# A change to a kernel

A Trainium2 kernel in raw Bass for eight cores. Each change is traced through the code before it is run; then its result is given, and at the end why.

## The inputs

From the reference program:

~~~python
kernel_name = 'mk_seq_postln_d1_jaxref_1024_1702a1'
def setup_inputs(seed: int = 0):
    np.random.seed(seed)
    _w = jnp.asarray
    def _L0_attn_setup():
        import jax, jax.numpy as jnp
        import numpy as np
        NUM_HEADS = 16
        key = jax.random.key(seed)
        ks = jax.random.split(key, 5)
        B, L, D = (2, 2048, 1024)
        x = jax.random.normal(ks[0], (B, L, D), dtype=jnp.float32)
        s = 1.0 / np.sqrt(D)
        Wqkv_w = jax.random.normal(ks[1], (3 * D, D), dtype=jnp.float32) * s
        Wqkv_b = jax.random.normal(ks[2], (3 * D,), dtype=jnp.float32) * 0.01
        out_w = jax.random.normal(ks[3], (D, D), dtype=jnp.float32) * s
        out_b = jax.random.normal(ks[4], (D,), dtype=jnp.float32) * 0.01
        return {'x': x, 'Wqkv_w': Wqkv_w, 'Wqkv_b': Wqkv_b, 'out_w': out_w, 'out_b': out_b}
    _L0_attn_in = _L0_attn_setup()
    def _L0_ffn_setup():
        import jax, jax.numpy as jnp
        import numpy as np
        DIM = 1024
        HIDDEN = 3072
        SCALE = 1.0 / 127.0
        def _dequant(w_int, dtype):
            return w_int.astype(dtype) * jnp.asarray(SCALE, dtype)
        key = jax.random.key(seed)
        k_x, k_g, k_u, k_d = jax.random.split(key, 4)
        x = jax.random.normal(k_x, (4, 2048, DIM), dtype=jnp.float32)
        w_gate = jax.random.randint(k_g, (HIDDEN, DIM), -127, 128, dtype=jnp.int32)
        w_up = jax.random.randint(k_u, (HIDDEN, DIM), -127, 128, dtype=jnp.int32)
        w_down = jax.random.randint(k_d, (DIM, HIDDEN), -127, 128, dtype=jnp.int32)
        return {'x': x, 'w_gate': w_gate, 'w_up': w_up, 'w_down': w_down}
    _L0_ffn_in = _L0_ffn_setup()
    _d = {
        "L0_attn_x": _L0_attn_in["x"],
        "L0_attn_Wqkv_w": _L0_attn_in["Wqkv_w"],
        "L0_attn_Wqkv_b": _L0_attn_in["Wqkv_b"],
        "L0_attn_out_w": _L0_attn_in["out_w"],
        "L0_attn_out_b": _L0_attn_in["out_b"],
        "L0_ffn_w_gate": _L0_ffn_in["w_gate"],
        "L0_ffn_w_up": _L0_ffn_in["w_up"],
        "L0_ffn_w_down": _L0_ffn_in["w_down"],
    }
    _x0 = _d["L0_attn_x"]
    _d["L0_attn_x"] = jax.random.normal(jax.random.fold_in(jax.random.key(seed), 1), (16, 2048, 1024), dtype=_x0.dtype)
    del _x0
    return _d
~~~

## The kernel

This version passes the check below.

~~~python
import contextlib
import numpy as np
import concourse.bass as bass
import concourse.mybir as mybir
from concourse.bass_utils import run_bass_kernel_spmd
F32 = mybir.dt.float32
BF16 = mybir.dt.bfloat16
I32 = mybir.dt.int32
AF = mybir.ActivationFunctionType
ALU = mybir.AluOpType
P = 128
D = 1024
DC = D // P
H3 = 3072
H3C = H3 // P
HEADS = 16
L = 2048
SEQS = 2
CHUNKS = SEQS * L // P
TILES = CHUNKS // 4
SCALE_K = 0.125
SQ = 1.0 / 127.0
EPS = 1e-5
SC, YO, ST, TR = 2, 4, 6, 7
SEMAPHORES = (
    "const", "cols", "vb", "ob", "wo0", "wo1", "xf0", "xf1", "xr0", "xr1", "tm0", "tm1", "fm0", "fm1",
    "wqk0", "wqk1", "wqk2", "wqk3", "wqk4", "wqk5", "wqk6", "wqk7", "wv0", "wv1",
    "cv2", "cv3", "cv4", "cv5", "cvd",
    "pair0", "pair1", "pair2", "pair3", "pair4", "pair5",
    "wd0", "wd1", "wd2", "wd3", "wd4", "wd5", "wd6",
    "lf0", "lf1", "lt0", "lt1", "lt2", "lt3", "out0", "out1", "out2",
    "proj", "kev", "qev", "vev", "kscale", "sc", "mask", "y", "yev", "S", "Sev", "kT", "ktev",
    "op", "xob", "res", "sq", "mean", "var", "sqrt", "rstd", "ln", "x1T", "x1ev",
    "g", "u", "silu", "h", "dn",
)
def at_slot(h):
    return 8 * (h // 8) + 4 * (h % 2) + (h % 8) // 2
def s_evacs(G):
    return G - G // 16
def gu_bank(f, hc):
    if f == 0 and hc < 12:
        return 0
    return 4 * (f % 2) + 2 * (hc % 2)
def dn_bank(f, cc):
    side = f % 2 if cc >= 2 else 1 - f % 2
    return 4 * side + 2 * (cc % 2)
WD_LOADS = [(0, 4), (4, 8), (8, 12), (12, 16), (16, 19), (19, 21), (21, 24)]
WD_OF = [i for i, (a, b) in enumerate(WD_LOADS) for _ in range(a, b)]
def build_core_program():
    nc = bass.Bass("TRN2", target_bir_lowering=False, dynamic_dma_scratch_size=8192)
    x_h = nc.dram_tensor("x", [SEQS * L, D], F32, kind="ExternalInput").ap()
    xT_h = nc.dram_tensor("xT", [TILES, P, DC, 512], F32, kind="ExternalInput").ap()
    wqk_h = nc.dram_tensor("wqk", [8, P, DC * 256], F32, kind="ExternalInput").ap()
    wv_h = nc.dram_tensor("wv", [2, P, DC * 512], F32, kind="ExternalInput").ap()
    cols_h = nc.dram_tensor("cols", [P, 16], F32, kind="ExternalInput").ap()
    vb_h = nc.dram_tensor("vb", [1, D], F32, kind="ExternalInput").ap()
    wo_h = nc.dram_tensor("wo", [2, P, DC * 512], F32, kind="ExternalInput").ap()
    ob_h = nc.dram_tensor("ob", [1, D], F32, kind="ExternalInput").ap()
    wgu_h = nc.dram_tensor("wgu", [6, P, 8192], I32, kind="ExternalInput").ap()
    wd_h = nc.dram_tensor("wd", [P, H3C * D], I32, kind="ExternalInput").ap()
    out_h = nc.dram_tensor("out", [SEQS * L, D], F32, kind="ExternalOutput").ap()
    wgu_scr = nc.dram_tensor("wgu_scr", [4, P, 8192], BF16, kind="Internal").ap()
    wd_scr = nc.dram_tensor("wd_scr", [P, H3C * D], BF16, kind="Internal").ap()
    x1t_scr = nc.dram_tensor("x1t_scr", [CHUNKS, P, D], BF16, kind="Internal").ap()
    x1f_scr = nc.dram_tensor("x1f_scr", [CHUNKS, P, D], BF16, kind="Internal").ap()
    probe = nc.alloc_sbuf_tensor("_base_probe", [P, 4], F32)
    top = [nc.lookup_mloc(probe).addr]
    def put(name, shape, dtype, offset):
        return nc.alloc_sbuf_tensor_at(name, shape, dtype, offset=offset)
    def at(name, shape, dtype):
        o = (top[0] + 63) // 64 * 64
        n = 1
        for s in shape[1:]:
            n *= s
        top[0] = o + n * mybir.dt.size(dtype)
        return put(name, shape, dtype, o), o
    wqk, base = at("wqk_bf", [P, 8, DC, 256], BF16)
    wv, _ = at("wv_bf", [P, 2, DC, 512], BF16)
    pairs = [None, None]
    pairs += [put("wgu%d" % j, [P, 2, DC, 512], BF16, base + 16384 * (j - 2)) for j in (2, 3, 4)]
    pairs[0], _ = at("wgu0", [P, 2, DC, 512], BF16)
    pairs[1], _ = at("wgu1", [P, 2, DC, 512], BF16)
    wo, base = at("wo_bf", [P, 2, DC, 512], BF16)
    pairs.append(put("wgu5", [P, 2, DC, 512], BF16, base))
    qk0, h_base = at("qk0", [P, 16, 512], BF16)
    v0, _ = at("v0", [P, 4, D], BF16)
    h_fm = put("h_fm", [P, H3C, 512], BF16, h_base)
    v1, wd_base = at("v1", [P, 4, D], BF16)
    qk1, _ = at("qk1", [P, 16, 512], BF16)
    at_sb, _ = at("at_sb", [P, 2, HEADS, P], BF16)
    k_tm, _ = at("k_tm", [P, 2, D], BF16)
    y_fm, _ = at("y_fm", [P, DC, P], BF16)
    x1f, _ = at("x1f", [P, 2, D], BF16)
    S_sb, _ = at("S_sb", [P, 512], BF16)
    vb_bc, _ = at("vb_bc", [P, D], BF16)
    ob_bc, _ = at("ob_bc", [P, D], BF16)
    top[0] = wd_base + H3C * D * 2
    wd = put("wd_bf", [P, H3C, D], BF16, wd_base)
    qk, v = (qk0, qk1), (v0, v1)
    x_fm, base = at("x_fm", [P, 2, DC, 512], BF16)
    x1_fm = put("x1_fm", [P, 2, 4, DC, P], BF16, base)
    h1f, _ = at("h1f", [P, 3, D], F32)
    xr, base = at("xr", [P, 2, D], F32)
    x1_in = put("x1_in", [P, 4, D], BF16, base)
    x1_tm, _ = at("x1_tm", [P, 2, D], BF16)
    silu_s, _ = at("silu_s", [P, 2, 512], BF16)
    sqs, _ = at("sqs", [P, D], BF16)
    ident, _ = at("ident", [P, P], BF16)
    mask, _ = at("mask", [P, P], BF16)
    cols, _ = at("cols_sb", [P, 16], F32)
    ones, _ = at("ones", [1, P], BF16)
    zeros, _ = at("zeros", [1, 512], BF16)
    eps, _ = at("eps", [P, 1], F32)
    stats, _ = at("stats", [P, 3, 8], F32)
    assert top[0] <= 229376, top[0]
    ps = nc.alloc_psum_tensor("ps", [P, 8, 512], F32)
    tr = ps[:, TR, :].bitcast(BF16)
    mask8 = mask[:].unsqueeze(1).to_broadcast([P, 8, P])
    def two(b):
        return ps[:, b:b + 2, :].rearrange("p a n -> p (a n)")
    with contextlib.ExitStack() as ctx:
        sem = {n: ctx.enter_context(nc.semaphore(n)) for n in SEMAPHORES}
        block = ctx.enter_context(nc.Block())
        @block.tensor
        def _(e):
            def projection(T, idx):
                b = idx % 2
                if idx == 0:
                    e.wait_ge(sem["xf%d" % (T % 2)], 16 * (T // 2 + 1))
                if T > 0 and idx < 2:
                    e.wait_ge(sem["vev"], 8 * T - 1 + idx)
                if idx < 16:
                    i = idx // 2
                    oc = i if b else 8 + i
                    if idx >= 2:
                        e.wait_ge(sem["qev" if b else "kev"], 8 * T + i)
                    if T == 0 and i % 2 == 0:
                        e.wait_ge(sem["wqk%d" % (oc // 2)], 16)
                    for kc in range(DC):
                        ins = e.matmul(ps[:, b, :], wqk[:, oc // 2, kc, (oc % 2) * P:(oc % 2 + 1) * P],
                                       x_fm[:, T % 2, kc, :], start=(kc == 0), stop=(kc == DC - 1))
                else:
                    s, n2 = (idx - 16) // 2, idx % 2
                    if idx < 18:
                        e.wait_ge(sem["qev" if b else "kev"], 8 * T + 8)
                        if T == 0:
                            e.wait_ge(sem["wv%d" % n2], 16)
                    else:
                        e.wait_ge(sem["vev"], 8 * T + idx - 17)
                    for kc in range(DC):
                        ins = e.matmul(ps[:, b, :], x_fm[:, T % 2, kc, s * P:(s + 1) * P],
                                       wv[:, n2, kc, :], start=(kc == 0), stop=(kc == DC - 1))
                ins.then_inc(sem["proj"], 1)
            def gate(f, hc):
                n = 24 * f + hc
                b = gu_bank(f, hc)
                if hc == 0:
                    e.wait_ge(sem["lf%d" % (f % 2)], 16 * (f // 2 + 1))
                if f == 0 and hc % 4 == 0:
                    e.wait_ge(sem["pair%d" % (hc // 4)], 16)
                if f == 0 and hc == 0:
                    e.wait_ge(sem["vev"], 8 * TILES - 1)
                elif f == 0 and hc <= 12:
                    e.wait_ge(sem["silu"], hc)
                elif f == 0 and hc == 13:
                    e.wait_ge(sem["mask"], 2 * CHUNKS)
                elif hc < 2:
                    e.wait_ge(sem["res"], CHUNKS + 4 * (f - 1) + hc + 1)
                else:
                    e.wait_ge(sem["silu"], n - 1)
                for kc in range(DC):
                    ins = e.matmul(ps[:, b, :], pairs[hc // 4][:, 0, kc, (hc % 4) * P:(hc % 4 + 1) * P],
                                   x1_fm[:, f % 2, :, kc, :], start=(kc == 0), stop=(kc == DC - 1))
                ins.then_inc(sem["g"], 1)
            def up(f, hc):
                n = 24 * f + hc
                b = gu_bank(f, hc) + 1
                if f == 0 and hc == 0:
                    e.wait_ge(sem["vev"], 8 * TILES)
                elif f == 0 and hc <= 12:
                    e.wait_ge(sem["h"], hc)
                elif hc >= 2 and not (f == 0 and hc == 13):
                    e.wait_ge(sem["h"], n - 1)
                for kc in range(DC):
                    ins = e.matmul(ps[:, b, :], pairs[hc // 4][:, 1, kc, (hc % 4) * P:(hc % 4 + 1) * P],
                                   x1_fm[:, f % 2, :, kc, :], start=(kc == 0), stop=(kc == DC - 1))
                ins.then_inc(sem["u"], 1)
            def fill(G, k):
                T, idx = G // 4, 6 * (G % 4) + k
                if T < TILES - 1:
                    projection(T + 1, idx)
                elif idx % 2 == 0:
                    gate(0, idx // 2)
                else:
                    up(0, idx // 2)
            def scores(G, half):
                T, c = G // 4, G % 4
                if c == 0 and half == 0:
                    e.wait_ge(sem["kev"], 8 * T + 8)
                    e.wait_ge(sem["qev"], 8 * T + 8)
                if 2 * G + half > 0:
                    e.wait_ge(sem["mask"], 2 * G + half)
                for h in range(8 * half, 8 * half + 8):
                    r0, q = 64 * (h % 2), (h % 8) // 2
                    ins = e.matmul(ps[:, SC + h % 2, q * P:(q + 1) * P],
                                   qk[T % 2][r0:r0 + 64, 8 + h // 2, c * P:(c + 1) * P],
                                   qk[T % 2][r0:r0 + 64, h // 2, c * P:(c + 1) * P],
                                   start=(q == 0), stop=(q == 3), skip_group_check=True)
                ins.then_inc(sem["sc"], 1)
            def attend(G):
                T, c, g = G // 4, G % 4, G % 16
                e.wait_ge(sem["mask"], 2 * G + 2)
                e.wait_ge(sem["vev"], 8 * T + 2 * c + 2)
                if G > 0:
                    e.wait_ge(sem["res"], G)
                for h in range(HEADS):
                    r0, pair = 64 * (h % 2), h // 2
                    ins = e.matmul(ps[r0:r0 + 64, YO + pair // 4, (pair % 4) * P:(pair % 4 + 1) * P],
                                   v[T % 2][:, c, h * 64:(h + 1) * 64], at_sb[:, G % 2, at_slot(h), :],
                                   start=(pair % 4 == 0), stop=(g == 0), skip_group_check=True)
                if g > 0:
                    e.wait_ge(sem["Sev"], s_evacs(G))
                    for h in range(HEADS):
                        r0, pair = 64 * (h % 2), h // 2
                        ins = e.matmul(ps[r0:r0 + 64, YO + pair // 4, (pair % 4) * P:(pair % 4 + 1) * P],
                                       S_sb[r0:r0 + 64, pair * 64:(pair + 1) * 64],
                                       qk[T % 2][r0:r0 + 64, pair, c * P:(c + 1) * P],
                                       start=False, stop=True, skip_group_check=True)
                ins.then_inc(sem["y"], 1)
            def update_state(G):
                T, c, g = G // 4, G % 4, G % 16
                if g == 15:
                    return
                e.wait_ge(sem["ktev"], G + 1)
                if g == 0:
                    if G > 0:
                        e.wait_ge(sem["Sev"], s_evacs(G - 1))
                    e.matmul(ps[:, ST, :], ones[0:1, :], zeros[0:1, :], start=True, stop=True,
                             skip_group_check=True)
                for h in range(HEADS):
                    r0, pair = 64 * (h % 2), h // 2
                    ins = e.matmul(ps[r0:r0 + 64, ST, pair * 64:(pair + 1) * 64],
                                   k_tm[:, G % 2, h * 64:(h + 1) * 64], v[T % 2][:, c, h * 64:(h + 1) * 64],
                                   start=False, stop=(g == 14), skip_group_check=True)
                ins.then_inc(sem["S"], 1)
            def out_projection(G):
                e.wait_ge(sem["yev"], G + 1)
                for n2 in range(2):
                    if G == 0:
                        e.wait_ge(sem["wo%d" % n2], 16)
                    for kc in range(DC):
                        ins = e.matmul(ps[:, YO + n2, :], y_fm[:, kc, :], wo[:, n2, kc, :],
                                       start=(kc == 0), stop=(kc == DC - 1))
                ins.then_inc(sem["op"], 1)
            def k_transposes(G):
                T, c = G // 4, G % 4
                if c == 0:
                    e.wait_ge(sem["kev"], 8 * T + 8)
                if G > 2:
                    e.wait_ge(sem["x1ev"], G - 2)
                for fc in range(DC):
                    ins = e.transpose(tr[:, fc * P:(fc + 1) * P], qk[T % 2][:, 8 + fc, c * P:(c + 1) * P], ident[:])
                ins.then_inc(sem["kT"], 1)
            def x1_transposes(G):
                e.wait_ge(sem["ln"], G + 1)
                e.wait_ge(sem["ktev"], min(G + 3, CHUNKS))
                if G > 0:
                    e.wait_ge(sem["x1ev"], G)
                for fc in range(DC):
                    ins = e.transpose(tr[:, fc * P:(fc + 1) * P], x1_tm[:, G % 2, fc * P:(fc + 1) * P], ident[:])
                ins.then_inc(sem["x1T"], 1)
            def down(f, cc):
                b = dn_bank(f, cc)
                n = CHUNKS + 4 * f + cc
                if cc >= 2:
                    e.wait_ge(sem["h"], 24 * f + 21 + cc)
                elif f > 0:
                    e.wait_ge(sem["res"], n - 1)
                elif cc == 0:
                    e.wait_ge(sem["res"], CHUNKS)
                else:
                    e.wait_ge(sem["x1ev"], CHUNKS)
                    e.wait_ge(sem["Sev"], s_evacs(CHUNKS - 1))
                for hc in range(H3C):
                    if cc == 0:
                        e.wait_ge(sem["h"], 24 * f + hc + 1)
                        if f == 0:
                            e.wait_ge(sem["wd%d" % WD_OF[hc]], 16)
                    for n2 in range(2):
                        ins = e.matmul(ps[:, b + n2, :], h_fm[:, hc, cc * P:(cc + 1) * P],
                                       wd[:, hc, n2 * 512:(n2 + 1) * 512],
                                       start=(hc == 0), stop=(hc == H3C - 1))
                ins.then_inc(sem["dn"], 1)
            e.wait_ge(sem["const"], 7)
            for idx in range(24):
                projection(0, idx)
                if idx == 18:
                    scores(0, 0)
                if idx == 20:
                    scores(0, 1)
                if idx == 22:
                    k_transposes(0)
            for G in range(CHUNKS):
                more = G + 1 < CHUNKS
                if more:
                    scores(G + 1, 0)
                fill(G, 0)
                attend(G)
                update_state(G)
                fill(G, 1)
                if more:
                    scores(G + 1, 1)
                fill(G, 2)
                if more:
                    k_transposes(G + 1)
                fill(G, 3)
                out_projection(G)
                fill(G, 4)
                if G > 0:
                    x1_transposes(G - 1)
                fill(G, 5)
            for hc in range(12, H3C):
                gate(0, hc)
                up(0, hc)
                if hc == 13:
                    x1_transposes(CHUNKS - 1)
            for f in range(TILES):
                for hc in range(H3C if f else 0):
                    gate(f, hc)
                    up(f, hc)
                for cc in range(4):
                    down(f, cc)
        @block.vector
        def _(e):
            def q_evacuation(T, i):
                e.wait_ge(sem["proj"], 24 * T + 2 * i + 2)
                e.tensor_scalar(qk[T % 2][:, i, :], ps[:, 1, :], 1.0, cols[:, i:i + 1],
                                ALU.mult, ALU.add).then_inc(sem["qev"], 1)
            def v_evacuation(T, j):
                e.wait_ge(sem["proj"], 24 * T + 16 + j + 1)
                s, n2 = j // 2, j % 2
                e.tensor_tensor(v[T % 2][:, s, n2 * 512:(n2 + 1) * 512], ps[:, n2, :],
                                vb_bc[:, n2 * 512:(n2 + 1) * 512], ALU.add).then_inc(sem["vev"], 1)
            def hidden(f, hc):
                n = 24 * f + hc
                e.wait_ge(sem["silu"], n + 1)
                e.wait_ge(sem["u"], n + 1)
                e.tensor_tensor(h_fm[:, hc, :], silu_s[:, n % 2, :], ps[:, gu_bank(f, hc) + 1, :],
                                ALU.mult).then_inc(sem["h"], 1)
            def fill(G, k):
                T, idx = G // 4, 6 * (G % 4) + k
                if T == TILES - 1:
                    if idx % 2:
                        hidden(0, idx // 2)
                elif idx >= 16:
                    v_evacuation(T + 1, idx - 16)
                elif idx % 2:
                    q_evacuation(T + 1, idx // 2)
            def causal(G, half):
                e.wait_ge(sem["sc"], 2 * G + half + 1)
                e.tensor_tensor(at_sb[:, G % 2, 8 * half:8 * half + 8, :],
                                ps[:, SC:SC + 2, :].rearrange("p a (b q) -> p (a b) q", q=P),
                                mask8, ALU.mult).then_inc(sem["mask"], 1)
            def residual(G):
                e.wait_ge(sem["op"], G + 1)
                e.wait_ge(sem["xob"], G + 1)
                if G > 2:
                    e.wait_ge(sem["ln"], G - 2)
                e.scalar_tensor_tensor(h1f[:, G % 3, :], two(YO), 1.0, xr[:, G % 2, :], ALU.mult, ALU.add,
                                       accum_out=stats[:, G % 3, 0:1]).then_inc(sem["res"], 1)
            def residual2(f, cc):
                n = CHUNKS + 4 * f + cc
                q = 4 * f + cc
                e.wait_ge(sem["dn"], q + 1)
                e.wait_ge(sem["lt%d" % cc], 16 * (f + 1))
                if q > 2:
                    e.wait_ge(sem["out%d" % (n % 3)], 16 * (q // 3))
                else:
                    e.wait_ge(sem["ln"], n - 2)
                e.scalar_tensor_tensor(h1f[:, n % 3, :], two(dn_bank(f, cc)), SQ * SQ, x1_in[:, cc, :],
                                       ALU.mult, ALU.add,
                                       accum_out=stats[:, n % 3, 0:1]).then_inc(sem["res"], 1)
            def moments(n):
                st = stats[:, n % 3, :]
                e.wait_ge(sem["res"], n + 1)
                e.tensor_scalar_mul(st[:, 2:3], st[:, 0:1], -1.0 / (D * D)).then_inc(sem["mean"], 1)
                e.tensor_scalar_mul(st[:, 3:4], st[:, 0:1], -1.0 / D).then_inc(sem["mean"], 1)
                e.wait_ge(sem["mean"], 2 * n + 2)
                e.wait_ge(sem["sq"], n + 1)
                e.scalar_tensor_tensor(st[:, 4:5], st[:, 0:1], st[:, 2:3], st[:, 1:2],
                                       ALU.mult, ALU.add).then_inc(sem["var"], 1)
            def reciprocal(n):
                e.wait_ge(sem["sqrt"], n + 1)
                e.reciprocal(stats[:, n % 3, 6:7], stats[:, n % 3, 5:6]).then_inc(sem["rstd"], 1)
            def x1_evacuation(G):
                e.wait_ge(sem["x1T"], G + 1)
                if G > 1:
                    e.wait_ge(sem["fm%d" % (G % 2)], 16 * (G // 2))
                e.tensor_copy(x1f[:, G % 2, :], tr).then_inc(sem["x1ev"], 1)
            e.wait_ge(sem["cols"], 16)
            e.tensor_scalar_mul(cols[:, 8:16], cols[:, 8:16], SCALE_K).then_inc(sem["kscale"], 1)
            e.wait_ge(sem["const"], 7)
            for idx in range(24):
                if idx == 16:
                    e.wait_ge(sem["vb"], 16)
                if idx >= 16:
                    v_evacuation(0, idx - 16)
                elif idx % 2:
                    q_evacuation(0, idx // 2)
                if idx == 18:
                    causal(0, 0)
                if idx == 20:
                    causal(0, 1)
            for G in range(CHUNKS):
                more = G + 1 < CHUNKS
                if more:
                    causal(G + 1, 0)
                fill(G, 0)
                fill(G, 1)
                if more:
                    causal(G + 1, 1)
                fill(G, 2)
                fill(G, 3)
                residual(G)
                fill(G, 4)
                moments(G)
                if G > 0:
                    x1_evacuation(G - 1)
                reciprocal(G)
                fill(G, 5)
            for f in range(TILES):
                for hc in range(0 if f else 12, H3C):
                    hidden(f, hc)
                    if f == 0 and hc == 13:
                        x1_evacuation(CHUNKS - 1)
                    if f > 0 and hc == 1:
                        reciprocal(CHUNKS + 4 * f - 1)
                for cc in range(4):
                    residual2(f, cc)
                    moments(CHUNKS + 4 * f + cc)
                    if cc < 3 or f == TILES - 1:
                        reciprocal(CHUNKS + 4 * f + cc)
        @block.scalar
        def _(e):
            def k_evacuation(T, i):
                e.wait_ge(sem["proj"], 24 * T + 2 * i + 1)
                e.activation(qk[T % 2][:, 8 + i, :], ps[:, 0, :], AF.Identity, bias=cols[:, 8 + i:9 + i],
                             scale=SCALE_K).then_inc(sem["kev"], 1)
            def silu(f, hc):
                n = 24 * f + hc
                e.wait_ge(sem["g"], n + 1)
                if n > 1:
                    e.wait_ge(sem["h"], n - 1)
                e.activation(silu_s[:, n % 2, :], ps[:, gu_bank(f, hc), :], AF.Silu,
                             scale=SQ).then_inc(sem["silu"], 1)
            def fill(G, k):
                T, idx = G // 4, 6 * (G % 4) + k
                if idx % 2 == 0:
                    if T == TILES - 1:
                        silu(0, idx // 2)
                    elif idx < 16:
                        k_evacuation(T + 1, idx // 2)
            def square(n):
                e.wait_ge(sem["res"], n + 1)
                e.activation(sqs[:], h1f[:, n % 3, :], AF.Square, scale=1.0 / 32.0,
                             accum_out=stats[:, n % 3, 1:2]).then_inc(sem["sq"], 1)
            def root(n):
                e.wait_ge(sem["var"], n + 1)
                e.activation(stats[:, n % 3, 5:6], stats[:, n % 3, 4:5], AF.Sqrt,
                             bias=eps[:]).then_inc(sem["sqrt"], 1)
            def k_tokens(G):
                e.wait_ge(sem["kT"], G + 1)
                e.activation(k_tm[:, G % 2, :], tr, AF.Copy).then_inc(sem["ktev"], 1)
            e.wait_ge(sem["kscale"], 1)
            e.wait_ge(sem["const"], 7)
            for idx in range(0, 16, 2):
                k_evacuation(0, idx // 2)
            k_tokens(0)
            for G in range(CHUNKS):
                fill(G, 0)
                e.wait_ge(sem["y"], G + 1)
                e.activation(y_fm[:].rearrange("p a n -> p (a n)"), two(YO), AF.Copy).then_inc(sem["yev"], 1)
                if (G + 1) % 16 > 0:
                    e.wait_ge(sem["S"], s_evacs(G + 1))
                    e.activation(S_sb[:], ps[:, ST, :], AF.Copy).then_inc(sem["Sev"], 1)
                fill(G, 2)
                if G + 1 < CHUNKS:
                    k_tokens(G + 1)
                fill(G, 4)
                square(G)
                root(G)
            for f in range(TILES):
                for hc in range(0 if f else 12, H3C):
                    silu(f, hc)
                    if f > 0 and hc == 1:
                        root(CHUNKS + 4 * f - 1)
                for cc in range(4):
                    square(CHUNKS + 4 * f + cc)
                    if cc < 3 or f == TILES - 1:
                        root(CHUNKS + 4 * f + cc)
        @block.gpsimd
        def _(e):
            def load_x_fm(T):
                if T > 1:
                    e.wait_ge(sem["proj"], 24 * (T - 1))
                e.dma_start(out=x_fm[:, T % 2, :, :], in_=xT_h[T],
                            max_dma_last_dim=8192).then_inc(sem["xf%d" % (T % 2)], 16)
            def convert(k):
                if k < 16:
                    c = slice((k % 4) * 2048, (k % 4 + 1) * 2048)
                    e.dma_start(out=wgu_scr[k // 4][:, c], in_=wgu_h[2 + k // 4][:, c],
                                max_dma_last_dim=8192).then_inc(sem["cv%d" % (2 + k // 4)], 16)
                elif k < 28:
                    c = slice((k - 16) * 2048, (k - 15) * 2048)
                    e.dma_start(out=wd_scr[:, c], in_=wd_h[:, c],
                                max_dma_last_dim=8192).then_inc(sem["cvd"], 16)
            def add_bias(G):
                e.wait_ge(sem["xr%d" % (G % 2)], 16 * (G // 2 + 1))
                e.tensor_tensor(xr[:, G % 2, :], xr[:, G % 2, :], ob_bc[:], ALU.add).then_inc(sem["xob"], 1)
            def normalise(n, dest):
                st = stats[:, n % 3, :]
                e.wait_ge(sem["rstd"], n + 1)
                e.tensor_scalar(dest, h1f[:, n % 3, :], st[:, 3:4], st[:, 6:7],
                                ALU.add, ALU.mult).then_inc(sem["ln"], 1)
            def load_wqk(i):
                e.dma_start(out=wqk[:, i, :, :], in_=wqk_h[i],
                            max_dma_last_dim=8192).then_inc(sem["wqk%d" % i], 16)
            load_x_fm(0)
            load_wqk(4)
            load_wqk(0)
            load_wqk(5)
            e.memset(ident[:], 0.0).then_inc(sem["const"], 1)
            e.wait_ge(sem["const"], 1)
            e.affine_select(out=ident[:], in_=ident[:], compare_op=ALU.not_equal, fill=1.0, base=0,
                            pattern=[[-1, P]], channel_multiplier=1).then_inc(sem["const"], 1)
            e.memset(mask[:], 1.0).then_inc(sem["const"], 1)
            e.wait_ge(sem["const"], 3)
            e.affine_select(out=mask[:], in_=mask[:], compare_op=ALU.is_ge, fill=0.0, base=0,
                            pattern=[[1, P]], channel_multiplier=-1).then_inc(sem["const"], 1)
            e.memset(ones[:], 1.0).then_inc(sem["const"], 1)
            e.memset(zeros[:], 0.0).then_inc(sem["const"], 1)
            e.memset(eps[:], EPS).then_inc(sem["const"], 1)
            for i in (1, 6, 2, 7, 3):
                load_wqk(i)
            e.dma_start(out=vb_bc[:], in_=vb_h.partition_broadcast(P)).then_inc(sem["vb"], 16)
            for n2 in range(2):
                e.dma_start(out=wv[:, n2, :, :], in_=wv_h[n2],
                            max_dma_last_dim=8192).then_inc(sem["wv%d" % n2], 16)
            load_x_fm(1)
            e.dma_start(out=ob_bc[:], in_=ob_h.partition_broadcast(P)).then_inc(sem["ob"], 16)
            for n2 in range(2):
                e.dma_start(out=wo[:, n2, :, :], in_=wo_h[n2],
                            max_dma_last_dim=8192).then_inc(sem["wo%d" % n2], 16)
            e.wait_ge(sem["ob"], 16)
            add_bias(0)
            for G in range(CHUNKS):
                T = G // 4
                if G + 1 < CHUNKS:
                    add_bias(G + 1)
                if G % 4 == 0 and T + 2 < TILES:
                    load_x_fm(T + 2)
                if G in (1, 2):
                    e.dma_start(out=pairs[G - 1][:].rearrange("p a b c -> p (a b c)"), in_=wgu_h[G - 1],
                                max_dma_last_dim=8192).then_inc(sem["pair%d" % (G - 1)], 16)
                if G >= 3:
                    convert(2 * (G - 3))
                    convert(2 * (G - 3) + 1)
                if G > 1:
                    e.wait_ge(sem["tm%d" % (G % 2)], 16 * (G // 2))
                    e.wait_ge(sem["x1T"], G - 1)
                normalise(G, x1_tm[:, G % 2, :])
            for n in range(CHUNKS, 2 * CHUNKS):
                normalise(n, h1f[:, n % 3, :])
        @block.sync
        def _(e):
            def load_xr(G):
                if G > 1:
                    e.wait_ge(sem["res"], G - 1)
                e.dma_start(out=xr[:, G % 2, :], in_=x_h[G * P:(G + 1) * P, :]).then_inc(sem["xr%d" % (G % 2)], 16)
            def store_x1(G):
                e.wait_ge(sem["ln"], G + 1)
                e.dma_start(out=x1t_scr[G], in_=x1_tm[:, G % 2, :]).then_inc(sem["tm%d" % (G % 2)], 16)
            def store_x1f(G):
                e.wait_ge(sem["x1ev"], G + 1)
                e.dma_start(out=x1f_scr[G], in_=x1f[:, G % 2, :]).then_inc(sem["fm%d" % (G % 2)], 16)
            def load_x1f(f):
                e.wait_ge(sem["fm0"], 16 * (2 * f + 2))
                e.wait_ge(sem["fm1"], 16 * (2 * f + 2))
                if f < 2:
                    e.wait_ge(sem["proj"], 24 * (TILES - 1 + f))
                else:
                    e.wait_ge(sem["u"], 24 * (f - 1))
                e.dma_start(out=x1_fm[:, f % 2, :, :, :].rearrange("p s k t -> p s (k t)"),
                            in_=x1f_scr[4 * f:4 * f + 4].rearrange("s p n -> p s n"),
                            ).then_inc(sem["lf%d" % (f % 2)], 16)
            def load_x1(f, cc):
                n = CHUNKS + 4 * f + cc
                e.wait_ge(sem["tm%d" % (cc % 2)], 16 * (2 * f + cc // 2 + 1))
                if f > 0:
                    e.wait_ge(sem["res"], n - 3)
                e.dma_start(out=x1_in[:, cc, :], in_=x1t_scr[4 * f + cc]).then_inc(sem["lt%d" % cc], 16)
            def load_pair(j):
                e.wait_ge(sem["cv%d" % j], 64)
                e.dma_start(out=pairs[j][:].rearrange("p a b c -> p (a b c)"),
                            in_=wgu_scr[j - 2]).then_inc(sem["pair%d" % j], 16)
            def load_wd(i):
                a, b = WD_LOADS[i]
                e.dma_start(out=wd[:, a:b, :].rearrange("p a n -> p (a n)"),
                            in_=wd_scr[:, a * D:b * D]).then_inc(sem["wd%d" % i], 16)
            def store_out(q):
                n = CHUNKS + q
                e.wait_ge(sem["ln"], n + 1)
                e.dma_start(out=out_h[q * P:(q + 1) * P, :], in_=h1f[:, n % 3, :]).then_inc(sem["out%d" % (n % 3)], 16)
            e.dma_start(out=cols[:], in_=cols_h).then_inc(sem["cols"], 16)
            e.wait_ge(sem["wv1"], 16)
            load_xr(0)
            load_xr(1)
            for G in range(CHUNKS):
                if G == CHUNKS - 6:
                    load_x1f(0)
                if G == CHUNKS - 4:
                    e.wait_ge(sem["proj"], 24 * TILES)
                    load_pair(2)
                    load_pair(3)
                    load_pair(4)
                    load_x1f(1)
                if G + 2 < CHUNKS:
                    load_xr(G + 2)
                store_x1(G)
                if G > 0:
                    store_x1f(G - 1)
            e.wait_ge(sem["op"], CHUNKS)
            e.wait_ge(sem["xob"], CHUNKS)
            load_pair(5)
            e.wait_ge(sem["cvd"], 16 * 12)
            for i in (6, 0, 1, 2, 3, 4):
                load_wd(i)
            e.wait_ge(sem["res"], CHUNKS)
            for cc in range(4):
                load_x1(0, cc)
            store_x1f(CHUNKS - 1)
            e.wait_ge(sem["fm0"], 16 * CHUNKS // 2)
            e.wait_ge(sem["fm1"], 16 * CHUNKS // 2)
            load_wd(5)
            for f in range(TILES):
                if f > 0 and f + 1 < TILES:
                    load_x1f(f + 1)
                for cc in range(4):
                    if f + 1 < TILES:
                        load_x1(f + 1, cc)
                    store_out(4 * f + cc)
            e.wait_ge(sem["out0"], 16 * 11)
            e.wait_ge(sem["out1"], 16 * 10)
            e.wait_ge(sem["out2"], 16 * 11)
    return nc
_NC_CACHE = {}
def kernel(L0_attn_x, L0_attn_Wqkv_w, L0_attn_Wqkv_b, L0_attn_out_w,
           L0_attn_out_b, L0_ffn_w_gate, L0_ffn_w_up, L0_ffn_w_down):
    x = np.ascontiguousarray(np.asarray(L0_attn_x, dtype=np.float32))
    wqkv = np.asarray(L0_attn_Wqkv_w, np.float32)
    bias = np.asarray(L0_attn_Wqkv_b, np.float32)
    wqk = np.ascontiguousarray(wqkv[:2 * D].reshape(8, 256, DC, P).transpose(0, 3, 2, 1)).reshape(8, P, DC * 256)
    wv = np.ascontiguousarray(wqkv[2 * D:].reshape(2, 512, DC, P).transpose(0, 3, 2, 1)).reshape(2, P, DC * 512)
    cols = np.ascontiguousarray(bias[:2 * D].reshape(16, P).T)
    vb = np.ascontiguousarray(bias[2 * D:].reshape(1, D))
    wo = np.ascontiguousarray(np.asarray(L0_attn_out_w, np.float32).reshape(2, 512, DC, P)
                              .transpose(0, 3, 2, 1)).reshape(2, P, DC * 512)
    ob = np.ascontiguousarray(np.asarray(L0_attn_out_b, np.float32).reshape(1, D))
    gu = np.stack([np.asarray(L0_ffn_w_gate, np.int32), np.asarray(L0_ffn_w_up, np.int32)])
    wgu = np.ascontiguousarray(gu.reshape(2, 6, 512, DC, P).transpose(1, 4, 0, 3, 2)).reshape(6, P, 8192)
    wd = np.ascontiguousarray(np.asarray(L0_ffn_w_down, np.int32).reshape(D, H3C, P)
                              .transpose(2, 1, 0)).reshape(P, H3C * D)
    if "nc" not in _NC_CACHE:
        _NC_CACHE["nc"] = build_core_program()
    nc = _NC_CACHE["nc"]
    in_maps = []
    for core in range(8):
        xc = x[2 * core:2 * core + 2].reshape(SEQS * L, D)
        xT = np.ascontiguousarray(xc.reshape(TILES, 512, DC, P).transpose(0, 3, 2, 1))
        in_maps.append({
            "x": np.ascontiguousarray(xc), "xT": xT, "wqk": wqk, "wv": wv, "cols": cols, "vb": vb,
            "wo": wo, "ob": ob, "wgu": wgu, "wd": wd,
        })
    res = run_bass_kernel_spmd(nc, in_maps, core_ids=list(range(8)))
    return np.concatenate([r["out"].reshape(SEQS, L, D) for r in res.results], axis=0)
~~~

## The check

Each version is built for the chip and then run in the instruction-level simulator with its race detector on. The run must end, and the outputs must be finite and agree with the reference within bounds. A version can fail by a data race, a semaphore race, a deadlock, NaN or inf, wrong values, a read of memory that it has not written, or a refusal by the build. The simulator fills memory that was never written with NaN and refuses most reads of bytes that still belong to an earlier tile. The race detector takes semaphore waits and drains, with what follows from them, as order. Queue order serves between TensorE's matmuls and transposes, except in the row-tile case below; on another engine it does not order a compute instruction's write after an earlier compute instruction's read, whatever the distance. It also counts as data races, when nothing orders them, two engines on one PSUM bank and 32-partition quadrant, reads included; two matmuls from different row tiles of one tiling mode into one bank and quadrant; and two Pool instructions in which different Q7 cores both read or both write the same 16 partitions, the cores being counted from each operand's start partition. A wait on an engine's compute instruction covers its earlier compute instructions. Most reads of SBUF or PSUM bytes last written under another tensor's name are refused, padding included.

## Change 1, to the kernel above

~~~diff
--- before.py
+++ after.py
@@ -23,20 +23,24 @@
 EPS = 1e-5
 SC, YO, ST, TR = 2, 4, 6, 7
 SEMAPHORES = (
-    "const", "cols", "vb", "ob", "wo0", "wo1", "xf0", "xf1", "xr0", "xr1", "tm0", "tm1", "fm0", "fm1",
+    "const", "cols", "vb", "ob", "wo0", "wo1", "xf0", "xf1", "xr0", "xr1", "ks0", "ks1", "kt0", "kt1", "tm0", "tm1", "fm0", "fm1",
     "wqk0", "wqk1", "wqk2", "wqk3", "wqk4", "wqk5", "wqk6", "wqk7", "wv0", "wv1",
     "cv2", "cv3", "cv4", "cv5", "cvd",
     "pair0", "pair1", "pair2", "pair3", "pair4", "pair5",
     "wd0", "wd1", "wd2", "wd3", "wd4", "wd5", "wd6",
     "lf0", "lf1", "lt0", "lt1", "lt2", "lt3", "out0", "out1", "out2",
-    "proj", "kev", "qev", "vev", "kscale", "sc", "mask", "y", "yev", "S", "Sev", "kT", "ktev",
-    "op", "xob", "res", "sq", "mean", "var", "sqrt", "rstd", "ln", "x1T", "x1ev",
+    "proj", "kev", "qev", "vev", "kscale", "sc", "mask", "y", "yev", "S", "Sev", "kT", "ktev", "kz",
+    "op", "xob", "res", "sq", "mean", "var", "sqrt", "rstd", "ln", "x1y",
     "g", "u", "silu", "h", "dn",
 )
 def at_slot(h):
     return 8 * (h // 8) + 4 * (h % 2) + (h % 8) // 2
 def s_evacs(G):
     return G - G // 16
+def k_turned(t):
+    return t - 1 - (t + 1) // 16
+def k_loads(t):
+    return t // 2 - (t % 2) * ((t + 1) // 16)
 def gu_bank(f, hc):
     if f == 0 and hc < 12:
         return 0
@@ -62,7 +66,8 @@
     wgu_scr = nc.dram_tensor("wgu_scr", [4, P, 8192], BF16, kind="Internal").ap()
     wd_scr = nc.dram_tensor("wd_scr", [P, H3C * D], BF16, kind="Internal").ap()
     x1t_scr = nc.dram_tensor("x1t_scr", [CHUNKS, P, D], BF16, kind="Internal").ap()
-    x1f_scr = nc.dram_tensor("x1f_scr", [CHUNKS, P, D], BF16, kind="Internal").ap()
+    x1y_scr = nc.dram_tensor("x1y_scr", [CHUNKS * 4, 32, 4, 256], BF16, kind="Internal").ap()
+    kz_scr = nc.dram_tensor("kz_scr", [2, 4, 32, 4, 256], BF16, kind="Internal").ap()
     probe = nc.alloc_sbuf_tensor("_base_probe", [P, 4], F32)
     top = [nc.lookup_mloc(probe).addr]
     def put(name, shape, dtype, offset):
@@ -89,8 +94,10 @@
     qk1, _ = at("qk1", [P, 16, 512], BF16)
     at_sb, _ = at("at_sb", [P, 2, HEADS, P], BF16)
     k_tm, _ = at("k_tm", [P, 2, D], BF16)
+    kl, _ = at("kl", [P, 2, 4, 256], BF16)
+    kz, _ = at("kz", [P, 2, D], BF16)
     y_fm, _ = at("y_fm", [P, DC, P], BF16)
-    x1f, _ = at("x1f", [P, 2, D], BF16)
+    x1y, _ = at("x1y", [P, 2, D], BF16)
     S_sb, _ = at("S_sb", [P, 512], BF16)
     vb_bc, _ = at("vb_bc", [P, D], BF16)
     ob_bc, _ = at("ob_bc", [P, D], BF16)
@@ -98,7 +105,7 @@
     wd = put("wd_bf", [P, H3C, D], BF16, wd_base)
     qk, v = (qk0, qk1), (v0, v1)
     x_fm, base = at("x_fm", [P, 2, DC, 512], BF16)
-    x1_fm = put("x1_fm", [P, 2, 4, DC, P], BF16, base)
+    x1_fm = put("x1_fm", [P, 2, 16, DC, 32], BF16, base)
     h1f, _ = at("h1f", [P, 3, D], F32)
     xr, base = at("xr", [P, 2, D], F32)
     x1_in = put("x1_in", [P, 4, D], BF16, base)
@@ -155,7 +162,7 @@
                 n = 24 * f + hc
                 b = gu_bank(f, hc)
                 if hc == 0:
-                    e.wait_ge(sem["lf%d" % (f % 2)], 16 * (f // 2 + 1))
+                    e.wait_ge(sem["lf%d" % (f % 2)], 64 * (f // 2 + 1))
                 if f == 0 and hc % 4 == 0:
                     e.wait_ge(sem["pair%d" % (hc // 4)], 16)
                 if f == 0 and hc == 0:
@@ -231,7 +238,7 @@
                 T, c, g = G // 4, G % 4, G % 16
                 if g == 15:
                     return
-                e.wait_ge(sem["ktev"], G + 1)
+                e.wait_ge(sem["ktev"], G + 1 - G // 16)
                 if g == 0:
                     if G > 0:
                         e.wait_ge(sem["Sev"], s_evacs(G - 1))
@@ -253,22 +260,13 @@
                                        start=(kc == 0), stop=(kc == DC - 1))
                 ins.then_inc(sem["op"], 1)
             def k_transposes(G):
-                T, c = G // 4, G % 4
-                if c == 0:
-                    e.wait_ge(sem["kev"], 8 * T + 8)
-                if G > 2:
-                    e.wait_ge(sem["x1ev"], G - 2)
+                if G == 0:
+                    e.wait_ge(sem["kev"], 8)
+                else:
+                    e.wait_ge(sem["ktev"], G)
                 for fc in range(DC):
-                    ins = e.transpose(tr[:, fc * P:(fc + 1) * P], qk[T % 2][:, 8 + fc, c * P:(c + 1) * P], ident[:])
+                    ins = e.transpose(tr[:, fc * P:(fc + 1) * P], qk[0][:, 8 + fc, G * P:(G + 1) * P], ident[:])
                 ins.then_inc(sem["kT"], 1)
-            def x1_transposes(G):
-                e.wait_ge(sem["ln"], G + 1)
-                e.wait_ge(sem["ktev"], min(G + 3, CHUNKS))
-                if G > 0:
-                    e.wait_ge(sem["x1ev"], G)
-                for fc in range(DC):
-                    ins = e.transpose(tr[:, fc * P:(fc + 1) * P], x1_tm[:, G % 2, fc * P:(fc + 1) * P], ident[:])
-                ins.then_inc(sem["x1T"], 1)
             def down(f, cc):
                 b = dn_bank(f, cc)
                 n = CHUNKS + 4 * f + cc
@@ -279,7 +277,6 @@
                 elif cc == 0:
                     e.wait_ge(sem["res"], CHUNKS)
                 else:
-                    e.wait_ge(sem["x1ev"], CHUNKS)
                     e.wait_ge(sem["Sev"], s_evacs(CHUNKS - 1))
                 for hc in range(H3C):
                     if cc == 0:
@@ -311,19 +308,15 @@
                 if more:
                     scores(G + 1, 1)
                 fill(G, 2)
-                if more:
-                    k_transposes(G + 1)
+                if G == 0:
+                    k_transposes(1)
                 fill(G, 3)
                 out_projection(G)
                 fill(G, 4)
-                if G > 0:
-                    x1_transposes(G - 1)
                 fill(G, 5)
             for hc in range(12, H3C):
                 gate(0, hc)
                 up(0, hc)
-                if hc == 13:
-                    x1_transposes(CHUNKS - 1)
             for f in range(TILES):
                 for hc in range(H3C if f else 0):
                     gate(f, hc)
@@ -392,11 +385,21 @@
             def reciprocal(n):
                 e.wait_ge(sem["sqrt"], n + 1)
                 e.reciprocal(stats[:, n % 3, 6:7], stats[:, n % 3, 5:6]).then_inc(sem["rstd"], 1)
-            def x1_evacuation(G):
-                e.wait_ge(sem["x1T"], G + 1)
+            def turn_x1(G):
+                e.wait_ge(sem["ln"], G + 1)
                 if G > 1:
                     e.wait_ge(sem["fm%d" % (G % 2)], 16 * (G // 2))
-                e.tensor_copy(x1f[:, G % 2, :], tr).then_inc(sem["x1ev"], 1)
+                e.transpose(x1y[:, G % 2, :], x1_tm[:, G % 2, :]).then_inc(sem["x1y"], 1)
+            def turn_k(t):
+                T, c = t // 4, t % 4
+                if c == 0:
+                    e.wait_ge(sem["kev"], 8 * T + 8)
+                if t > 3:
+                    n = k_loads(t - 2) if (t - 2) % 16 != 15 else k_loads(t - 4)
+                    e.wait_ge(sem["ks%d" % (t % 2)], 16 * n)
+                e.transpose(kz[:, t % 2, :].rearrange("p (j f b) -> p j f b", j=4, b=32),
+                            qk[T % 2][:, 8:16, c * P:(c + 1) * P].rearrange("p f (j a) -> p j f a", a=32),
+                            ).then_inc(sem["kz"], 1)
             e.wait_ge(sem["cols"], 16)
             e.tensor_scalar_mul(cols[:, 8:16], cols[:, 8:16], SCALE_K).then_inc(sem["kscale"], 1)
             e.wait_ge(sem["const"], 7)
@@ -425,14 +428,16 @@
                 fill(G, 4)
                 moments(G)
                 if G > 0:
-                    x1_evacuation(G - 1)
+                    turn_x1(G - 1)
                 reciprocal(G)
                 fill(G, 5)
+                if G + 2 < CHUNKS and G % 16 != 13:
+                    turn_k(G + 2)
             for f in range(TILES):
                 for hc in range(0 if f else 12, H3C):
                     hidden(f, hc)
                     if f == 0 and hc == 13:
-                        x1_evacuation(CHUNKS - 1)
+                        turn_x1(CHUNKS - 1)
                     if f > 0 and hc == 1:
                         reciprocal(CHUNKS + 4 * f - 1)
                 for cc in range(4):
@@ -444,6 +449,8 @@
         def _(e):
             def k_evacuation(T, i):
                 e.wait_ge(sem["proj"], 24 * T + 2 * i + 1)
+                if T > 1 and i == 0:
+                    e.wait_ge(sem["kz"], k_turned(4 * T - 5))
                 e.activation(qk[T % 2][:, 8 + i, :], ps[:, 0, :], AF.Identity, bias=cols[:, 8 + i:9 + i],
                              scale=SCALE_K).then_inc(sem["kev"], 1)
             def silu(f, hc):
@@ -469,8 +476,15 @@
                 e.activation(stats[:, n % 3, 5:6], stats[:, n % 3, 4:5], AF.Sqrt,
                              bias=eps[:]).then_inc(sem["sqrt"], 1)
             def k_tokens(G):
-                e.wait_ge(sem["kT"], G + 1)
-                e.activation(k_tm[:, G % 2, :], tr, AF.Copy).then_inc(sem["ktev"], 1)
+                if G < 2:
+                    e.wait_ge(sem["kT"], G + 1)
+                    e.activation(k_tm[:, G, :], tr, AF.Copy).then_inc(sem["ktev"], 1)
+                else:
+                    e.wait_ge(sem["kt%d" % (G % 2)], 64 * k_loads(G))
+                    e.wait_ge(sem["S"], s_evacs(G - 1))
+                    e.activation(k_tm[:, G % 2, :].rearrange("p (f i b) -> p f i b", i=4, b=32),
+                                 kl[:, G % 2, :, :].rearrange("p i (f b) -> p f i b", b=32),
+                                 AF.Copy).then_inc(sem["ktev"], 1)
             e.wait_ge(sem["kscale"], 1)
             e.wait_ge(sem["const"], 7)
             for idx in range(0, 16, 2):
@@ -484,9 +498,11 @@
                     e.wait_ge(sem["S"], s_evacs(G + 1))
                     e.activation(S_sb[:], ps[:, ST, :], AF.Copy).then_inc(sem["Sev"], 1)
                 fill(G, 2)
-                if G + 1 < CHUNKS:
+                if G == 0:
+                    k_tokens(1)
+                fill(G, 4)
+                if 0 < G < CHUNKS - 1 and G % 16 != 14:
                     k_tokens(G + 1)
-                fill(G, 4)
                 square(G)
                 root(G)
             for f in range(TILES):
@@ -567,7 +583,7 @@
                     convert(2 * (G - 3) + 1)
                 if G > 1:
                     e.wait_ge(sem["tm%d" % (G % 2)], 16 * (G // 2))
-                    e.wait_ge(sem["x1T"], G - 1)
+                    e.wait_ge(sem["x1y"], G - 1)
                 normalise(G, x1_tm[:, G % 2, :])
             for n in range(CHUNKS, 2 * CHUNKS):
                 normalise(n, h1f[:, n % 3, :])
@@ -580,9 +596,22 @@
             def store_x1(G):
                 e.wait_ge(sem["ln"], G + 1)
                 e.dma_start(out=x1t_scr[G], in_=x1_tm[:, G % 2, :]).then_inc(sem["tm%d" % (G % 2)], 16)
-            def store_x1f(G):
-                e.wait_ge(sem["x1ev"], G + 1)
-                e.dma_start(out=x1f_scr[G], in_=x1f[:, G % 2, :]).then_inc(sem["fm%d" % (G % 2)], 16)
+            def store_k(t):
+                e.wait_ge(sem["kz"], k_turned(t))
+                e.dma_start(out=kz_scr[t % 2].rearrange("i a j n -> (i a) (j n)"),
+                            in_=kz[:, t % 2, :]).then_inc(sem["ks%d" % (t % 2)], 16)
+            def load_k(t):
+                e.wait_ge(sem["ks%d" % (t % 2)], 16 * k_loads(t))
+                if t > 3:
+                    e.wait_ge(sem["ktev"], t - 1 - (t - 1) // 16)
+                for j in range(4):
+                    e.dma_start(out=kl[32 * j:32 * j + 32, t % 2, :, :],
+                                in_=kz_scr[t % 2, :, :, j, :].rearrange("i a n -> a i n"),
+                                ).then_inc(sem["kt%d" % (t % 2)], 16)
+            def store_x1y(G):
+                e.wait_ge(sem["x1y"], G + 1)
+                e.dma_start(out=x1y_scr[4 * G:4 * G + 4].rearrange("i b j n -> (i b) (j n)"),
+                            in_=x1y[:, G % 2, :]).then_inc(sem["fm%d" % (G % 2)], 16)
             def load_x1f(f):
                 e.wait_ge(sem["fm0"], 16 * (2 * f + 2))
                 e.wait_ge(sem["fm1"], 16 * (2 * f + 2))
@@ -590,9 +619,10 @@
                     e.wait_ge(sem["proj"], 24 * (TILES - 1 + f))
                 else:
                     e.wait_ge(sem["u"], 24 * (f - 1))
-                e.dma_start(out=x1_fm[:, f % 2, :, :, :].rearrange("p s k t -> p s (k t)"),
-                            in_=x1f_scr[4 * f:4 * f + 4].rearrange("s p n -> p s n"),
-                            ).then_inc(sem["lf%d" % (f % 2)], 16)
+                for j in range(4):
+                    e.dma_start(out=x1_fm[32 * j:32 * j + 32, f % 2, :, :, :].rearrange("p c k a -> p c (k a)"),
+                                in_=x1y_scr[16 * f:16 * f + 16, :, j, :].rearrange("c b n -> b c n"),
+                                ).then_inc(sem["lf%d" % (f % 2)], 16)
             def load_x1(f, cc):
                 n = CHUNKS + 4 * f + cc
                 e.wait_ge(sem["tm%d" % (cc % 2)], 16 * (2 * f + cc // 2 + 1))
@@ -616,6 +646,9 @@
             load_xr(0)
             load_xr(1)
             for G in range(CHUNKS):
+                if 0 < G < CHUNKS - 1 and G % 16 != 14:
+                    store_k(G + 1)
+                    load_k(G + 1)
                 if G == CHUNKS - 6:
                     load_x1f(0)
                 if G == CHUNKS - 4:
@@ -628,7 +661,7 @@
                     load_xr(G + 2)
                 store_x1(G)
                 if G > 0:
-                    store_x1f(G - 1)
+                    store_x1y(G - 1)
             e.wait_ge(sem["op"], CHUNKS)
             e.wait_ge(sem["xob"], CHUNKS)
             load_pair(5)
@@ -638,7 +671,7 @@
             e.wait_ge(sem["res"], CHUNKS)
             for cc in range(4):
                 load_x1(0, cc)
-            store_x1f(CHUNKS - 1)
+            store_x1y(CHUNKS - 1)
             e.wait_ge(sem["fm0"], 16 * CHUNKS // 2)
             e.wait_ge(sem["fm1"], 16 * CHUNKS // 2)
             load_wd(5)
@@ -667,7 +700,7 @@
                               .transpose(0, 3, 2, 1)).reshape(2, P, DC * 512)
     ob = np.ascontiguousarray(np.asarray(L0_attn_out_b, np.float32).reshape(1, D))
     gu = np.stack([np.asarray(L0_ffn_w_gate, np.int32), np.asarray(L0_ffn_w_up, np.int32)])
-    wgu = np.ascontiguousarray(gu.reshape(2, 6, 512, DC, P).transpose(1, 4, 0, 3, 2)).reshape(6, P, 8192)
+    wgu = np.ascontiguousarray(gu.reshape(2, 6, 512, 4, DC, 32).transpose(1, 3, 5, 0, 4, 2)).reshape(6, P, 8192)
     wd = np.ascontiguousarray(np.asarray(L0_ffn_w_down, np.int32).reshape(D, H3C, P)
                               .transpose(2, 1, 0)).reshape(P, H3C * D)
     if "nc" not in _NC_CACHE:
~~~

### Trace

1. The hunks, in order.
 - `SEMAPHORES`: adds `ks0/1`, `kt0/1`, `kz`; `x1T` and `x1ev` become `x1y`. Helpers `k_turned` and `k_loads` are new.
 - DRAM scratch: `x1f_scr` becomes `x1y_scr` [128, 32, 4, 256], and `kz_scr` [2, 4, 32, 4, 256] is new.
 - SBUF: `kl` and `kz` are placed after `k_tm`; `x1f` becomes `x1y`; `x1_fm` becomes [P, 2, 16, DC, 32].
 - TensorE: `gate` waits 64 per load; `update_state` has a new `ktev` count; K transposes remain only for chunks 0 and 1; `x1_transposes` is gone, and one `x1ev` wait in `down` is gone.
 - VectorE: `turn_x1` and `turn_k` use 32×32 transposes.
 - ScalarE: a `kz` wait is added before K evacuation, `k_tokens` has two forms, and its call moves.
 - GpSimd: the `x1T` wait becomes `x1y`.
 - Sync: `store_k`, `load_k`, `store_x1y`, and `load_x1f` as four DMAs.
 - Host: the `wgu` layout is permuted.

2. Values of the new K path. `turn_k` puts qk[32i+b, 8+f, 32j+a] into kz[32i+a, j, f, b], the 32×32 block behaviour the Trainium skill gives for the VectorE transpose. `store_k` writes kz_scr[i, a, j, (f b)]. `load_k` takes `kz_scr[t % 2, :, :, j, :]` to kl[32j+a, i, (f b)]. The copy gives k_tm[32j+a, f, i, b], that is token 32j+a and feature 128f+32i+b. That is the required token-major K.

3. Values of the x1 path. `turn_x1` gives x1y[32i+a, 32m+b] = x1[32i+b, 32m+a]. With m = 8j+k, the load puts feature 256j+32k+a on partition 32j+a, chunk k. The host reshape `(2, 6, 512, 4, DC, 32)` with transpose `(1, 3, 5, 0, 4, 2)` puts weight feature 256j+32k+a at the same place. The contraction agrees, and the moving operand is [P, 16, 32], still 512 columns.

4. Counts. k_turned(2)=1, k_turned(14)=13, k_turned(16)=14: chunk 15 is skipped by `G % 16 != 13`. k_loads on odd slots: t=13 gives 6, t=17 gives 8-1=7. On even slots: t=14 gives 7, t=16 gives 8. Both fit the loads issued. For t=17 the `ks` guard in `turn_k` has (t-2)%16 = 15, so it takes k_loads(13)=6, the last store that slot had. `update_state(17)` waits `ktev` for 17+1-1=17; turns 0..14, 16 and 17 give 17. The counts hold.

5. SBUF placement: do `kl` and `kz` still fit in the region that `wd` covers? The region starts at `wd_base`, the address of `v1`. Offsets from it, in bytes per partition:
 - `v1` 4·1024·2 = 8192, ends 8192.
 - `qk1` 16·512·2 = 16384, ends 24576.
 - `at_sb` 2·16·128·2 = 8192, ends 32768.
 - `k_tm` 4096, ends 36864.
 - `kl` 2·4·256·2 = 4096, ends 40960.
 - `kz` 4096, ends 45056.
 - `y_fm` 2048, ends 47104.
 - `x1y` 4096, ends 51200.
 - `S_sb` 1024, ends 52224.
 - `vb_bc` 2048, ends 54272.
 - `ob_bc` 2048, ends 56320.

 All are multiples of 64, so there is no padding. Next comes `top[0] = wd_base + H3C * D * 2`, and 24·1024·2 = 49152. This assigns the pointer instead of taking a maximum, so it moves back by 7168 bytes. Before the change the sum was 48128, inside 49152; the 8192 added bytes take it past.

6. What lies there? `x_fm` is the next `at`, at 49152, and slot 0 is DC·512·2 = 8192 bytes: 49152 to 57344. It covers `x1y` slot 1 (49152–51200), `S_sb` (51200–52224), `vb_bc` (52224–54272) and `ob_bc` (54272–56320). `assert top[0] <= 229376` does not see it, since the reset makes the final top the same as before. `alloc_sbuf_tensor_at` accepts deliberate overlaps such as `h_fm` on `qk0`, so the printed code shows nothing that refuses this one.

7. First accesses to the shared bytes. GpSimd issues `load_x_fm(0)` first, writing x_fm[:, 0] and raising `xf0`. Later on the same queue, with only `const` waits between, it issues `e.dma_start(out=vb_bc[:], ...)`. Does anything order the two writes? GpSimd never waits on `xf0`; the `const` waits cover Pool's own memsets and selects only. The Trainium skill states that two DMAs through the same engine are not ordered, and only the completion semaphore orders them. So bytes 52224–54272 (x_fm slot 0, chunks kc 3 and 4) are written by two unordered DMAs.

8. Does the reader side add a fault as well? TensorE's `projection(0, idx)` reads all eight chunks of x_fm[:, 0] for idx 0..15, after `xf0` ≥ 16. The `vb_bc` write has no wait on `proj`, so it is also unordered with these reads. `ob_bc` covers chunks 5 and 6 the same way: its DMA follows `load_x_fm(1)`, whose `if T > 1` wait does not apply. If the bias lands before a projection reads, that read is of bytes written under another name. That depends on the `vb_bc` write having already happened, and that write is itself the unordered access.

9. Later overlaps, briefly. `load_x_fm(2)` overwrites `vb_bc` while `v_evacuation` still needs it, and `S_sb`, evacuated on each G, lies inside chunk 2 of slot 0. Each would give wrong values or more races, after the first one.

10. Remaining places. PSUM bank 7 now carries only K transposes 0 and 1: `k_transposes(1)` waits `ktev` ≥ 1, which closes the rewrite. Removing the `x1ev` wait in `down(0, 1)`, banks 6 and 7: the last bank-7 reader is `k_tokens(1)`, long covered by `ktev` in `update_state`. In `load_k` the four DMAs of one slot share `kt`, and the wait asks for the full 64 per turn; the next turn's DMAs wait on `ktev`, which follows that wait, so no partial count can satisfy it. `k_tokens` waits `S` at s_evacs(G-1) before rewriting k_tm, which covers the reader two chunks back. None of these fails.

11. Weighing. The dataflow of the new transposes holds, in values and in counts. The allocation does not: `kl` and `kz` push `x1y`, `S_sb`, `vb_bc` and `ob_bc` past the reset pointer and under `x_fm`. The first meeting is the `vb_bc` DMA against the `x_fm` slot 0 DMA, which no wait orders on any schedule. Misnamed reads and wrong values rank behind, because they need that write first. The expected outcome is a data race on SBUF early in the start-up.

Verdict before the run: it fails with a data race (chance of passing: 3 in 100).

### Result

The version failed with a data race.

~~~text
RaceCondition: Single-core race (core 0)
WRITE(vb_bc_64) without proper synchronization with prior op WRITE(x_fm_67) that updates xf0 to 16, but this WRITE only waited on xf0 >= 0. Both are SDMA packets (numbered per (queue, engine) ring, over the whole run, in the order their producers registered them): prior is packets on SWDGE queue 0 (qPoolDynamic) engines 0,1,2,3,4,5,6,7,8,9,10,11,12,13,14,15 (#0 on engine 0); current is packets on SWDGE queue 0 (qPoolDynamic) engines 0,1,2,3,4,5,6,7,8,9,10,11,12,13,14,15 (#9 on engine 0): same ring (engine 0), but no packet from #0 up to (not including) #9 carries DMB or WB, and a bit on the la [cut]
Prior Instruction I-12922 :  PL DMACopy out=[dt.bfloat16@x_fm_67_set:[[8192, 128], [2048, 2], [1, 2048]]] in=[dt.float32@xT_set:[[4096, 128], [2048, 2], [1, 2048]]] queue=qPoolDynamic mode=Copy oob_is_err=True cce_op=AluOpType.bypass single_packet=False ant_dge_precooked=False  update:S[xf0]+=16
Current Instruction I-12942 :  PL DMACopy out=[dt.bfloat16@vb_bc_64_set:[[1024, 128], [1, 1024]]] in=[dt.float32@vb_set:[[0, 128], [1, 1024]]] queue=qPoolDynamic mode=Copy oob_is_err=True cce_op=AluOpType.bypass single_packet=False ant_dge_precooked=False  update:S[vb]+=16
~~~

## Trying a fix

Steps 5 to 7 found this. Prior I-12922 is `load_x_fm(0)`, whose `xf0` count of 16 nobody on Pool awaits; current I-12942 writes `vb_bc`. The message, cut near its end, places packets #0 and #9 on one ring. The buffers need separate bytes, not a wait.

~~~diff
--- before.py
+++ after.py
@@ -83,7 +83,11 @@
     wv, _ = at("wv_bf", [P, 2, DC, 512], BF16)
     pairs = [None, None]
-    pairs += [put("wgu%d" % j, [P, 2, DC, 512], BF16, base + 16384 * (j - 2)) for j in (2, 3, 4)]
+    pairs += [put("wgu%d" % j, [P, 2, DC, 512], BF16, base + 16384 * (j - 2)) for j in (2, 3)]
+    pairs[1] = put("wgu1", [P, 2, DC, 512], BF16, base + 32768)
     pairs[0], _ = at("wgu0", [P, 2, DC, 512], BF16)
-    pairs[1], _ = at("wgu1", [P, 2, DC, 512], BF16)
+    wgu4, base = at("wgu4", [P, 2, DC, 512], BF16)
+    pairs.append(wgu4)
+    kl = put("kl", [P, 2, 4, 256], BF16, base)
+    kz = put("kz", [P, 2, D], BF16, base + 4096)
     wo, base = at("wo_bf", [P, 2, DC, 512], BF16)
     pairs.append(put("wgu5", [P, 2, DC, 512], BF16, base))
@@ -95,6 +99,4 @@
     at_sb, _ = at("at_sb", [P, 2, HEADS, P], BF16)
     k_tm, _ = at("k_tm", [P, 2, D], BF16)
-    kl, _ = at("kl", [P, 2, 4, 256], BF16)
-    kz, _ = at("kz", [P, 2, D], BF16)
     y_fm, _ = at("y_fm", [P, DC, P], BF16)
     x1y, _ = at("x1y", [P, 2, D], BF16)
@@ -102,4 +104,5 @@
     vb_bc, _ = at("vb_bc", [P, D], BF16)
     ob_bc, _ = at("ob_bc", [P, D], BF16)
+    assert top[0] <= wd_base + H3C * D * 2, top[0]
     top[0] = wd_base + H3C * D * 2
     wd = put("wd_bf", [P, H3C, D], BF16, wd_base)
@@ -576,7 +579,10 @@
                 if G % 4 == 0 and T + 2 < TILES:
                     load_x_fm(T + 2)
-                if G in (1, 2):
-                    e.dma_start(out=pairs[G - 1][:].rearrange("p a b c -> p (a b c)"), in_=wgu_h[G - 1],
-                                max_dma_last_dim=8192).then_inc(sem["pair%d" % (G - 1)], 16)
+                if G in (1, CHUNKS - 4):
+                    j = min(G - 1, 1)
+                    if j == 1:
+                        e.wait_ge(sem["proj"], 24 * TILES)
+                    e.dma_start(out=pairs[j][:].rearrange("p a b c -> p (a b c)"), in_=wgu_h[j],
+                                max_dma_last_dim=8192).then_inc(sem["pair%d" % j], 16)
                 if G >= 3:
                     convert(2 * (G - 3))
@@ -656,5 +662,4 @@
                     load_pair(2)
                     load_pair(3)
-                    load_pair(4)
                     load_x1f(1)
                 if G + 2 < CHUNKS:
@@ -663,4 +668,6 @@
                 if G > 0:
                     store_x1y(G - 1)
+            e.wait_ge(sem["ktev"], CHUNKS - 2)
+            load_pair(4)
             e.wait_ge(sem["op"], CHUNKS)
             e.wait_ge(sem["xob"], CHUNKS)
~~~

Moving `kl` and `kz` into the block now kept for `wgu4` brings the `wd` region back to 48128 of 49152 bytes without growing the total. `wgu1` takes the old `wgu4` bytes after `proj` 192; `wgu4` loads after `ktev` 30, which counts every K chunk except 15 and 31. Neither wait closes a cycle. The remaining risk is a hidden fault in the untried 32×32 transposes or strided DMAs, whose values and orders hold on recount. Chance of passing: 77 in 100.

The patched version passed the check.

The run confirms that the new K and x1 paths work, in the simulator only, once `kl` and `kz` share bytes only with `wgu4`, which is loaded after their last use. The patch cures the fault and keeps the change. It gives up the early load of `wgu1`, for which Pool now waits on `proj`, and the load of `wgu4` beside the last K chunks. The added assert guards the region's end. No run tested one hunk alone.

## Why change 1 failed

The passing kernel has the same two DMAs. There they were protected by disjoint addresses, as 48128 lies below 49152.

The deciding rule is on the Trainium skill's DMA page, and the message applies it: sharing a queue or engine does not order a DMA's write after an earlier DMA's write; here a wait on the earlier one's full completion count would, and Pool has none. Within one ring, where no packet between carries DMB or WB, the ring by itself orders only a write after an earlier packet's read.

On a chip. The overlap would do harm: two tensors that are live together share bytes (not run on a chip).

The trace in hindsight. Steps 5 to 7 decided it, and the message confirms the pair.

Step 9 is false in "`S_sb`, evacuated on each G": `if (G + 1) % 16 > 0` skips G = 15 and 31, so it is 30 of 32. The overlap it draws on stands. Step 10 is false in "PSUM bank 7 now carries only K transposes 0 and 1": those are the only transposes left there, but `down(0, 1)` writes banks 6 and 7, as the same step says, and `up(1, 1)` writes bank 7. What the step draws from it, that the last reader of a transpose there is `k_tokens(1)`, stands.

The later overlaps of steps 8 and 9 are absent from the patched version; in the failing one the run stopped before it could show them.

The first result settles that the build accepts the overlapping placement. The patched version leaves the transposes, layouts and counts of steps 2 to 4 as they were, so its pass bears those steps out. It also bears out the waits of step 10.

To carry over. When buffers are added to a region whose end is set by assigning the pointer, add up the region in bytes against that assigned end; an assert on the final top does not see the overrun.
